# A change to a kernel

A Trainium2 kernel in Tile for eight cores. Each change is traced through the code before it is run; then its result is given, and at the end why.

## The inputs

From the reference program:

~~~python
kernel_name = 'mk_seq_postln_d1_jaxref_r8_ee2948'
_drawn_inputs = setup_float32
def setup_float32(seed: int=0):
    np.random.seed(seed)
    _w = jnp.asarray
    def _L0_attn_setup():
        import jax, jax.numpy as jnp
        import numpy as np
        D_MODEL = 128
        N_HEADS = 16
        SEQ_LEN = 256
        BATCH = 4
        D_HEAD = D_MODEL // N_HEADS
        key = jax.random.key(0)
        ks = jax.random.split(key, 5)
        s = 1.0 / np.sqrt(D_MODEL)
        x = jax.random.normal(ks[0], (BATCH, SEQ_LEN, D_MODEL), dtype=jnp.float32)
        W_qkv = jax.random.uniform(ks[1], (3 * D_MODEL, D_MODEL), jnp.float32, -s, s)
        b_qkv = jax.random.uniform(ks[2], (3 * D_MODEL,), jnp.float32, -s, s)
        W_o = jax.random.uniform(ks[3], (D_MODEL, D_MODEL), jnp.float32, -s, s)
        b_o = jax.random.uniform(ks[4], (D_MODEL,), jnp.float32, -s, s)
        return {'x': x, 'W_qkv': W_qkv, 'b_qkv': b_qkv, 'W_o': W_o, 'b_o': b_o}
    _L0_attn_in = _L0_attn_setup()
    def _L0_ffn_setup():
        import jax, jax.numpy as jnp
        import numpy as np
        B, T, D = (2, 256, 128)
        DCD = 512
        RET = 128
        NEXP = 512
        NKEYS = 64
        H = 4
        KPH = 8
        key = jax.random.key(0)
        ks = jax.random.split(key, 10)
        s = lambda k, shape, scale: jax.random.normal(k, shape, jnp.float32) * scale
        return {'hidden_states': jax.random.normal(ks[0], (B, T, D), jnp.float32), 'Wg': s(ks[1], (D, DCD), 0.02), 'bg': jnp.zeros((DCD,), jnp.float32), 'Wu': s(ks[2], (D, DCD), 0.02), 'bu': jnp.zeros((DCD,), jnp.float32), 'Wd': s(ks[3], (DCD, D), 0.02), 'bd': jnp.zeros((D,), jnp.float32), 'Wq': s(ks[4], (D, RET * H), 0.02), 'keys': s(ks[5], (H, NKEYS, 2, RET // 2), 0.02), 'down_embed': s(ks[6], (NEXP, D), 0.02), 'up_embed': s(ks[7], (NEXP, D), 0.02)}
    _L0_ffn_in = _L0_ffn_setup()
    _d = {'L0_attn_x': _L0_attn_in['x'], 'L0_attn_W_qkv': _L0_attn_in['W_qkv'], 'L0_attn_b_qkv': _L0_attn_in['b_qkv'], 'L0_attn_W_o': _L0_attn_in['W_o'], 'L0_attn_b_o': _L0_attn_in['b_o'], 'L0_ffn_Wg': _L0_ffn_in['Wg'], 'L0_ffn_bg': _L0_ffn_in['bg'], 'L0_ffn_Wu': _L0_ffn_in['Wu'], 'L0_ffn_bu': _L0_ffn_in['bu'], 'L0_ffn_Wd': _L0_ffn_in['Wd'], 'L0_ffn_bd': _L0_ffn_in['bd'], 'L0_ffn_Wq': _L0_ffn_in['Wq'], 'L0_ffn_keys': _L0_ffn_in['keys'], 'L0_ffn_down_embed': _L0_ffn_in['down_embed'], 'L0_ffn_up_embed': _L0_ffn_in['up_embed']}
    _x0 = _d['L0_attn_x']
    _d['L0_attn_x'] = jax.random.normal(jax.random.fold_in(jax.random.key(0), 1), (4, 1024, 128), dtype=_x0.dtype)
    del _x0
    return _d
def setup_float32(seed=0):
    import zlib
    import numpy as np
    out = dict(_drawn_inputs(seed))
    spreads = {'L0_ffn_bg': (0.0, 0.8), 'L0_ffn_bu': (0.0, 0.8), 'L0_ffn_bd': (0.0, 0.1)}
    factors = {'L0_ffn_Wg': 4.416,
     'L0_ffn_Wu': 4.35,
     'L0_ffn_Wd': 3.949,
     'L0_ffn_Wq': 8.0,
     'L0_ffn_keys': 8.0,
     'L0_ffn_down_embed': 7.049,
     'L0_ffn_up_embed': 7.42}
    for name, (base, spread) in spreads.items():
        noise = np.random.default_rng([zlib.crc32(name.encode()), seed]).standard_normal(out[name].shape)
        drawn = base * np.exp(spread * noise) if base else spread * noise
        out[name] = jnp.asarray(drawn.astype(out[name].dtype))
    for name, factor in factors.items():
        out[name] = (out[name] * factor).astype(out[name].dtype)
    return out
def setup_inputs():
    return {k: jnp.asarray(v).astype(jnp.bfloat16) for k, v in setup_float32(0).items()}
~~~

## The kernel

This version passes the check below.

~~~python
import ml_dtypes
import numpy as np
from concourse import bass, mybir
from concourse.replica_groups import get_cc_xor_peer_info
ACT = mybir.ActivationFunctionType
ALU = mybir.AluOpType
AX = mybir.AxisListType
ENG = mybir.EngineType
BF = mybir.dt.bfloat16
F32 = mybir.dt.float32
I32 = mybir.dt.int32
NEG = -1.0e30
EPS = 1e-5
SAFE = 50.0
RT8 = float(1.0 / np.sqrt(8.0))
def input_shard_spec():
    return {"L0_attn_x": (("core_a", "core_b"), None, None)}
def kernel(tc, ins, outs):
    nc = tc.nc
    x = ins["L0_attn_x"]
    out = outs[0]
    bf = ml_dtypes.bfloat16
    k_ = np.arange(128)[:, None]
    i_ = np.arange(64)[None, :]
    q_ = np.arange(128)[:, None]
    c_ = np.arange(256)[None, :]
    eye_d = nc.inline_tensor(np.eye(128, dtype=bf), name="eye_c")
    cmask = np.stack(
        [
            np.concatenate([np.where(k_ <= 2 * i_ + hf, 0.0, NEG), np.where(c_ <= 2 * q_ + hf, 0.0, NEG)], axis=1)
            for hf in (0, 1)
        ]
    ).astype(bf)
    cmask_d = nc.inline_tensor(cmask, name="cmask_c")
    p_ = np.arange(128)[:, None]
    fc = np.concatenate(
        [
            ((p_ % 32) // 8 == np.arange(4)[None, :]),
            (p_ // 8 == np.arange(16)[None, :]),
            (p_ == np.arange(16)[None, :]),
        ],
        axis=1,
    ).astype(np.float32)
    fc_d = nc.inline_tensor(fc, name="fc_c")
    with (
        tc.sbuf_pool(name="const", bufs=1) as cp,
        tc.sbuf_pool(name="work", bufs=2) as wp,
        tc.sbuf_pool(name="pp", bufs=4) as pp,
        tc.sbuf_pool(name="psl", bufs=2) as psl,
        tc.psum_pool(name="ps_s", bufs=2) as ps_s,
        tc.psum_pool(name="ps_o", bufs=1) as ps_o,
        tc.psum_pool(name="ps_m", bufs=3) as ps_m,
    ):
        half_sp = nc.sync.partition_id() & 1
        half_pe = nc.tensor.partition_id() & 1
        half_pool = nc.gpsimd.partition_id() & 1
        def mm(shape, dt=F32):
            t = ps_m.tile([128, 512], F32, name="mm", tag="mm")
            v = t[:] if dt == F32 else t[:].bitcast(dt)
            return v[: shape[0], : shape[1]]
        ident = cp.tile([128, 128], BF, name="ident")
        wqkv = cp.tile([128, 3, 128], BF, name="wqkv")
        xn = cp.tile([128, 4, 2, 128], BF, name="xn")
        cm = cp.tile([128, 320], BF, name="cm")
        fct = cp.tile([128, 36], F32, name="fct")
        bqkv = cp.tile([128, 3], BF, name="bqkv")
        rows = cp.tile([128, 1280], BF, name="rows")
        va = cp.tile([128, 8, 16, 9], BF, name="va")
        pz = [cp.tile([128, 16, 128], BF, name=f"pz{t}") for t in range(2)]
        ones = cp.tile([128, 128], BF, name="ones")
        mhalf = cp.tile([128, 1], F32, name="mhalf")
        warm = cp.tile([128, 1], F32, name="warm")
        xr = x[0].rearrange("(c p two) d -> p c two d", two=2, p=128)
        nc.sync.dma_start(out=xn[:, 0:1], in_=xr[:, 0:1])
        nc.scalar.dma_start(out=ident[:], in_=eye_d[:, :])
        nc.scalar.dma_start(out=wqkv[:], in_=ins["L0_attn_W_qkv"][:, :].rearrange("(a p) d -> p a d", p=128))
        with nc.allow_non_contiguous_dma(reason="bias columns"):
            nc.sync.dma_start(out=bqkv[:], in_=ins["L0_attn_b_qkv"][:].rearrange("(a p) -> p a", p=128))
        nc.sync.dma_start(out=fct[:], in_=fc_d[:, :])
        nc.sync.dma_start(out=cm[:, 0:64], in_=cmask_d[bass.ds(half_sp, 1), :, 0:64].rearrange("o p d -> (o p) d"))
        nc.sync.dma_start(out=xn[:, 1:4], in_=xr[:, 1:4])
        jm = fct[:, 0:4]
        hm = fct[:, 4:20]
        r16 = fct[:, 20:36]
        wqm = cp.tile([128, 576], BF, name="wqm")
        nc.vector.memset(wqm[:].bitcast(F32), 0.0)
        nc.vector.memset(mhalf[:], -0.5)
        nc.scalar.activation(warm[:], mhalf[:], ACT.Exp)
        nc.gpsimd.memset(va[:, :, :, 8], 1.0)
        nc.gpsimd.memset(pz[0][:, :, 0:64], 0.0)
        nc.gpsimd.memset(rows[:].bitcast(F32), 0.0)
        nc.gpsimd.memset(ones[:], 1.0)
        nc.gpsimd.memset(pz[1][:, :, 0:64], 0.0)
        wo = cp.tile([128, 128], BF, name="wo")
        nc.sync.dma_start(out=wo[:], in_=ins["L0_attn_W_o"][:, :])
        wq = cp.tile([128, 4, 2, 64], BF, name="wq")
        for p in range(2):
            nc.sync.dma_start(
                out=wq[:, :, p, :], in_=ins["L0_ffn_Wq"][:, p * 256 : (p + 1) * 256].rearrange("d (h n) -> d h n", h=4)
            )
        keys = cp.tile([128, 2, 128], BF, name="keys")
        nc.sync.dma_start(
            out=keys[:],
            in_=ins["L0_ffn_keys"][:, :, :, :].rearrange("h k p n -> (h k) (p n)").rearrange("(a q) n -> q a n", q=128),
        )
        de = cp.tile([128, 4, 128], BF, name="de")
        nc.sync.dma_start(out=de[:], in_=ins["L0_ffn_down_embed"][:, :].rearrange("(c p) d -> p c d", p=128))
        nc.sync.dma_start(out=rows[0:1, 1152:1280], in_=ins["L0_attn_b_o"][None, :])
        wg = cp.tile([128, 512], BF, name="wg")
        nc.sync.dma_start(out=wg[:], in_=ins["L0_ffn_Wg"][:, :])
        nc.sync.dma_start(out=rows[0:1, 0:512], in_=ins["L0_ffn_bg"][None, :])
        wu = cp.tile([128, 512], BF, name="wu")
        nc.sync.dma_start(out=wu[:], in_=ins["L0_ffn_Wu"][:, :])
        nc.sync.dma_start(out=rows[0:1, 512:1024], in_=ins["L0_ffn_bu"][None, :])
        wd = cp.tile([128, 4, 128], BF, name="wd")
        nc.sync.dma_start(out=wd[:], in_=ins["L0_ffn_Wd"][:, :].rearrange("(c p) d -> p c d", p=128))
        ue = cp.tile([128, 4, 128], BF, name="ue")
        nc.sync.dma_start(out=ue[:], in_=ins["L0_ffn_up_embed"][:, :].rearrange("(c p) d -> p c d", p=128))
        nc.sync.dma_start(out=rows[0:1, 1024:1152], in_=ins["L0_ffn_bd"][None, :])
        nc.sync.dma_start(out=cm[:, 64:320], in_=cmask_d[bass.ds(half_sp, 1), :, 64:320].rearrange("o p d -> (o p) d"))
        wT = cp.tile([128, 256], BF, name="wT")
        wqT1 = cp.tile([128, 128], BF, name="wqT1")
        bqf = cp.tile([128, 3], F32, name="bqf")
        bqm = cp.tile([128, 4], F32, name="bqm")
        xT = cp.tile([128, 1024], BF, name="xT")
        qT = cp.tile([128, 512], BF, name="qT")
        kT = cp.tile([128, 1024], BF, name="kT")
        qm = cp.tile([128, 4, 512], BF, name="qm")
        xq = cp.tile([128, 4, 128], BF, name="xq")
        def transpose_x(c):
            px = mm([128, 256], BF)
            for e in range(2):
                nc.tensor.transpose(px[:, e * 128 : (e + 1) * 128], xn[:, c, e, :], ident[:])
            nc.scalar.copy(
                xT[:, c * 256 : (c + 1) * 256].rearrange("d (p e) -> d p e", e=2),
                px.rearrange("d (e p) -> d p e", e=2),
            )
        def my_tokens(c, n):
            v = xT[:, c * 256 : (c + n) * 256].rearrange("d (i two) -> d i two", two=2)
            return v[:, :, bass.ds(half_pe, 1)].rearrange("d i o -> d (i o)")
        def project_k(c):
            cs = slice(c * 256, (c + 1) * 256)
            pk = mm([128, 256])
            nc.tensor.matmul(pk, lhsT=wT[:, 0:128], rhs=xT[:, cs], start=True, stop=True)
            nc.scalar.activation(kT[:, cs], pk, ACT.Identity, bias=bqf[:, 1:2])
        def project_q(c):
            pq = mm([128, 512])
            for j in range(4):
                nc.tensor.matmul(
                    pq[:, j * 128 : (j + 1) * 128],
                    lhsT=wqm[:, j * 136 : j * 136 + 128],
                    rhs=my_tokens(c, 1),
                    start=True,
                    stop=True,
                )
            nc.vector.tensor_tensor(
                qm[:, :, c * 128 : (c + 1) * 128],
                pq.rearrange("p (j q) -> p j q", j=4),
                bqm[:, :, None].to_broadcast([128, 4, 128]),
                op=ALU.add,
            )
        def project_v(c):
            pv = mm([128, 256])
            for a in range(2):
                cs = slice(c * 256 + a * 128, c * 256 + (a + 1) * 128)
                nc.tensor.matmul(
                    pv[:, a * 128 : (a + 1) * 128], lhsT=xT[:, cs], rhs=wT[:, 128:256], start=True, stop=True
                )
            nc.vector.tensor_copy(
                va[:, 2 * c : 2 * (c + 1), :, 0:8], pv.rearrange("p (a h d) -> p a h d", h=16, d=8)
            )
        def first_block():
            transpose_x(0)
            pw = mm([128, 384], BF)
            for a in range(3):
                nc.tensor.transpose(pw[:, a * 128 : (a + 1) * 128], wqkv[:, a, :], ident[:])
            nc.vector.tensor_copy(
                wqm[:].rearrange("x (j r) -> x j r", r=144)[:, :, 0:128].rearrange("x j (g k) -> x j g k", k=32)[:, :, :, 0:8],
                pw[:, 0:128].rearrange("x (g j k) -> x j g k", j=4, k=8),
            )
            nc.vector.tensor_copy(wT[:], pw[:, 128:384])
            nc.vector.tensor_copy(wqT1[:], pw[:, 0:128])
            nc.vector.tensor_copy(bqf[:], bqkv[:])
            nc.vector.tensor_tensor(bqm[:], jm, bqf[:, 0:1].to_broadcast([128, 4]), op=ALU.mult)
            project_q(0)
            project_k(0)
        def more_blocks():
            project_v(0)
            yield
            for c in range(1, 4):
                transpose_x(c)
                yield
                project_k(c)
                yield
                project_q(c)
                yield
                project_v(c)
                yield
        nc.gpsimd.tensor_copy(xq[:], xn[:, :, bass.ds(half_pool, 1), :].rearrange("p c o d -> p (c o) d"))
        onslow = cp.tile([128, 4, 128], BF, name="onslow")
        restm = cp.tile([128, 128], BF, name="restm")
        o_tiles = {}
        def scores(t, kt, hh, negm=None):
            s = ps_s.tile([128, 2, 512], F32, name="s", tag="s")
            diag, diag2 = kt == 2 * t, kt == 2 * t + 1
            more = negm is not None
            for b in range(2):
                g = 2 * hh + b
                lo = t * 128 + (64 if diag2 else 0)
                w = 64 if diag2 else 128
                nc.tensor.matmul(
                    s[:, b, 0 : 4 * w].rearrange("p (j q) -> p j q", j=4),
                    lhsT=kT[32 * g : 32 * g + 32, kt * 128 : (kt + 1) * 128],
                    rhs=qm[32 * g : 32 * g + 32, :, lo : lo + w],
                    start=True,
                    stop=not (diag or diag2 or more),
                    skip_group_check=True,
                )
            for b in range(2):
                g = 2 * hh + b
                w = 64 if diag2 else 128
                sv = s[:, b, 0 : 4 * w].rearrange("p (j q) -> p j q", j=4)
                if more:
                    nc.tensor.matmul(
                        sv,
                        lhsT=ones[:],
                        rhs=negm[:, 4 * g : 4 * g + 4, 128 - w : 128],
                        start=False,
                        stop=not (diag or diag2),
                        skip_group_check=True,
                    )
                if diag or diag2:
                    nc.tensor.matmul(
                        sv[:, :, 0:64],
                        lhsT=ident[:],
                        rhs=cm[:, None, 0:64].to_broadcast([128, 4, 64]),
                        start=False,
                        stop=True,
                        skip_group_check=True,
                    )
            if diag2:
                p = pz[t % 2][:, 8 * hh : 8 * hh + 8, :]
                nc.scalar.activation(
                    p[:, :, 64:128].rearrange("p (b j) q -> p b j q", b=2),
                    s[:, :, 0:256].rearrange("p b (j q) -> p b j q", j=4),
                    ACT.Exp,
                    scale=RT8,
                )
            else:
                pt_ = (psl if more else pp).tile([128, 8, 128], BF, name="p", tag="p")
                p = pt_[:]
                nc.scalar.activation(p.rearrange("p h q -> p (h q)"), s[:].rearrange("p b q -> p (b q)"), ACT.Exp, scale=RT8)
            return p
        def values(t, kt, hh, p):
            if kt == 0 and hh == 0:
                o_tiles[t] = ps_o.tile([128, 16, 9], F32, name="o_ps")
            o_ps = o_tiles[t]
            for h in range(8):
                nc.tensor.matmul(
                    o_ps[:, hh * 8 + h, :],
                    lhsT=p[:, h, :],
                    rhs=va[:, kt, hh * 8 + h, :],
                    start=kt == 0 and hh == 0 and h == 0,
                    stop=kt == 2 * t + 1 and hh == 1 and h == 7,
                    skip_group_check=True,
                )
        def normalise(t, on):
            o_ps = o_tiles[t]
            rec = wp.tile([128, 16], F32, name="rec")
            nc.vector.reciprocal(rec[:], o_ps[:, :, 8])
            nc.vector.tensor_tensor(
                on.rearrange("p (h d) -> p h d", h=16),
                o_ps[:, :, 0:8],
                rec[:, :, None].to_broadcast([128, 16, 8]),
                op=ALU.mult,
            )
        sqq = cp.tile([128, 12, 128], BF, name="sqq")
        hmb = cp.tile([128, 16], BF, name="hmb")
        nq = cp.tile([128, 2, 16], BF, name="nq")
        n2 = cp.tile([16, 2], F32, name="n2")
        n3 = cp.tile([16, 1], F32, name="n3")
        good = cp.tile([128, 1], BF, name="good")
        bad = cp.tile([128, 1], I32, name="bad")
        def bound():
            pq = mm([128, 512])
            nc.tensor.matmul(pq, lhsT=wqT1[:], rhs=my_tokens(0, 4), start=True, stop=True)
            nc.vector.tensor_scalar(qT[:], pq, bqf[:, 0:1], None, op0=ALU.add)
            nc.gpsimd.tensor_tensor(sqq[:, 0:4].rearrange("p a b -> p (a b)"), qT[:], qT[:], op=ALU.mult)
            nc.gpsimd.tensor_tensor(sqq[:, 4:12].rearrange("p a b -> p (a b)"), kT[:], kT[:], op=ALU.mult)
            yield
            yield
            yield
            yield
            pn2 = mm([128, 192])
            for a in range(12):
                nc.tensor.matmul(pn2[:, a * 16 : (a + 1) * 16], lhsT=sqq[:, a, :], rhs=hmb[:], start=True, stop=True)
            nc.vector.tensor_reduce(
                nq[:, 0], pn2[:, 0:64].rearrange("p (a h) -> p h a", h=16), axis=AX.X, op=ALU.max
            )
            nc.vector.tensor_reduce(
                nq[:, 1], pn2[:, 64:192].rearrange("p (a h) -> p h a", h=16), axis=AX.X, op=ALU.max
            )
            yield
            pn3 = mm([16, 256], BF)
            for a in range(2):
                nc.tensor.transpose(pn3[:, a * 128 : (a + 1) * 128], nq[:, a], ident[:])
            nc.vector.tensor_reduce(n2[:], pn3.rearrange("p (a t) -> p a t", a=2), axis=AX.X, op=ALU.max)
            nc.vector.tensor_tensor(n3[:], n2[:, 0:1], n2[:, 1:2], op=ALU.mult)
            nc.vector.tensor_scalar(good[0:16], n3[:], 8.0 * SAFE * SAFE, None, op0=ALU.is_le)
            yield
            pgd = mm([128, 1])
            nc.tensor.matmul(pgd, lhsT=ones[:], rhs=good[:], start=True, stop=True)
            nc.vector.tensor_scalar(bad[:], pgd, 15.5, None, op0=ALU.is_lt)
            yield
        def slow_attention():
            for t in range(4):
                nk = 256 * (t + 1)
                m2 = wp.tile([128, 2, 16], F32, name="m2")
                for h in range(16):
                    g, j = h // 4, h % 4
                    for c in range(0, nk, 512):
                        n = min(512, nk - c)
                        s = ps_s.tile([128, 2, 512], F32, name="s", tag="s")
                        last = c + n == nk
                        nc.tensor.matmul(
                            s[:, 0, 0:n],
                            lhsT=qm[32 * g : 32 * g + 32, j, t * 128 : (t + 1) * 128],
                            rhs=kT[32 * g : 32 * g + 32, c : c + n],
                            start=True,
                            stop=not last,
                            skip_group_check=True,
                        )
                        if last:
                            nc.tensor.matmul(
                                s[:, 0, n - 256 : n],
                                lhsT=ident[:],
                                rhs=cm[:, 64:320],
                                start=False,
                                stop=True,
                                skip_group_check=True,
                            )
                        nc.vector.tensor_reduce(m2[:, c // 512, h : h + 1], s[:, 0, 0:n], axis=AX.X, op=ALU.max)
                nm = wp.tile([128, 16], BF, name="nm")
                if nk > 512:
                    nc.vector.tensor_tensor(m2[:, 0, :], m2[:, 0, :], m2[:, 1, :], op=ALU.max)
                nc.vector.tensor_scalar(nm[:], m2[:, 0, :], -1.0, None, op0=ALU.mult)
                pn = mm([16, 128], BF)
                nc.tensor.transpose(pn, nm[:], ident[:])
                negm = wp.tile([128, 16, 128], BF, name="negm")
                nc.vector.memset(negm[:].rearrange("p a b -> p (a b)").bitcast(F32), 0.0)
                for h in range(16):
                    nc.vector.tensor_scalar(negm[0:16, h, :], pn, r16[0:16, h : h + 1], None, op0=ALU.mult)
                for kt in range(2 * t + 2):
                    for hh in range(2):
                        values(t, kt, hh, scores(t, kt, hh, negm))
                normalise(t, onslow[:, t, :])
        woT = cp.tile([128, 128], BF, name="woT")
        wqT = cp.tile([128, 4, 128], BF, name="wqT")
        kbd = cp.tile([128, 4, 2, 64], BF, name="kbd")
        wsim = cp.tile([128, 4, 2, 64], BF, name="wsim")
        deT = cp.tile([128, 512], BF, name="deT")
        wdh = cp.tile([128, 4, 128], BF, name="wdh")
        ueh = cp.tile([128, 4, 128], BF, name="ueh")
        every = cp.tile([128, 4, 8, 128], BF, name="every")
        def weights():
            p1 = mm([128, 128], BF)
            nc.tensor.transpose(p1, wo[:], ident[:])
            nc.vector.tensor_copy(woT[:], p1)
            yield
            pb = mm([1, 128])
            nc.tensor.matmul(pb, lhsT=bqkv[:, 2:3], rhs=woT[:], start=True, stop=True)
            nc.vector.tensor_tensor(rows[0:1, 1152:1280], pb, rows[0:1, 1152:1280], op=ALU.add)
            yield
            p1 = mm([128, 512], BF)
            for h in range(4):
                nc.tensor.transpose(
                    p1[:, h * 128 : (h + 1) * 128], wq[:, h].rearrange("d p n -> d (p n)"), ident[:]
                )
            nc.vector.tensor_copy(wqT[:], p1.rearrange("p (a b) -> p a b", a=4))
            yield
            p1 = mm([128, 256], BF)
            for a in range(2):
                nc.tensor.transpose(p1[:, a * 128 : (a + 1) * 128], keys[:, a, :], ident[:])
            for p in range(2):
                nc.vector.tensor_copy(
                    kbd[64 * p : 64 * p + 64, :, p, :],
                    p1[64 * p : 64 * p + 64, :].rearrange("n (h k) -> n h k", h=4),
                )
            yield
            p1 = mm([128, 512])
            for h in range(4):
                nc.tensor.matmul(
                    p1[:, h * 128 : (h + 1) * 128],
                    lhsT=wqT[:, h, :],
                    rhs=kbd[:, h, :, :].rearrange("n p k -> n (p k)"),
                    start=True,
                    stop=True,
                )
            nc.vector.tensor_copy(wsim[:].rearrange("p a b c -> p (a b c)"), p1)
            yield
            p1 = mm([128, 512], BF)
            for c in range(4):
                nc.tensor.transpose(p1[:, c * 128 : (c + 1) * 128], de[:, c, :], ident[:])
            nc.vector.tensor_copy(deT[:], p1)
            yield
        def ln_stats(r):
            st = wp.tile([128, 6], F32, name="st")
            nc.vector.bn_stats(st[:], r)
            mv = wp.tile([128, 2], F32, name="mv")
            nc.vector.bn_aggr(mv[:], st[:])
            ve = wp.tile([128, 1], F32, name="ve")
            nc.vector.tensor_scalar(ve[:], mv[:, 1:2], EPS, None, op0=ALU.add)
            rs = wp.tile([128, 1], F32, name="rs")
            nc.gpsimd.tensor_tensor(rs[:], ve[:], mhalf[:], op=ALU.pow)
            return mv, rs
        def ln_apply(r, o, mv, rs):
            nc.vector.tensor_scalar(o, r, mv[:, 0:1], rs[:], op0=ALU.subtract, op1=ALU.mult)
        def ffn(t, on):
            tail = t == 3
            nc.vector.copy_predicated(on, bad[:].to_broadcast([128, 128]), onslow[:, t, :])
            p1 = mm([128, 128], BF)
            nc.tensor.transpose(p1, on, ident[:])
            oT = wp.tile([128, 128], BF, name="oT")
            nc.vector.tensor_copy(oT[:], p1)
            yield
            p2 = mm([128, 128])
            nc.tensor.matmul(p2, lhsT=ones[:], rhs=rows[:, 1152:1280], start=True, stop=False)
            nc.tensor.matmul(p2, lhsT=ident[:], rhs=xq[:, t, :], start=False, stop=False)
            nc.tensor.matmul(p2, lhsT=oT[:], rhs=woT[:], start=False, stop=True)
            mv, rs = ln_stats(p2)
            yield
            hb = wp.tile([128, 128], BF, name="hb")
            ln_apply(p2, hb[:], mv, rs)
            yield
            p1 = mm([128, 128], BF)
            nc.tensor.transpose(p1, hb[:], ident[:])
            hT = wp.tile([128, 128], BF, name="hT")
            nc.vector.tensor_copy(hT[:], p1)
            yield
            p1 = mm([128, 512])
            nc.tensor.matmul(p1, lhsT=hT[:], rhs=wsim[:].rearrange("p a b c -> p (a b c)"), start=True, stop=True)
            sim = wp.tile([128, 4, 2, 64], F32, name="sim")
            nc.scalar.copy(sim[:].rearrange("p a b c -> p (a b c)"), p1)
            mx = wp.tile([128, 4, 2, 8], F32, name="mx")
            for h in range(4):
                for p in range(2):
                    nc.vector.max(mx[:, h, p, :], sim[:, h, p, :])
            z = wp.tile([128, 4, 88], F32, name="z")
            e = wp.tile([128, 4, 88], F32, name="e")
            nc.gpsimd.tensor_tensor(
                z[:, :, 24:88], sim[:, :, 1, :], mx[:, :, 1, 0:1].to_broadcast([128, 4, 64]), op=ALU.subtract
            )
            nc.gpsimd.tensor_tensor(
                z[:, :, 0:8], sim[:, :, 0, 0:8], mx[:, :, 0, 0:1].to_broadcast([128, 4, 8]), op=ALU.subtract
            )
            nc.vector.tensor_tensor(
                z[:, :, 8:24].rearrange("p h (a k) -> p h a k", a=2),
                mx[:],
                mx[:, :, :, 0:1].to_broadcast([128, 4, 2, 8]),
                op=ALU.subtract,
            )
            if not tail:
                yield
            pg = mm([128, 512])
            for c in range(4):
                cs = slice(c * 128, (c + 1) * 128)
                nc.tensor.matmul(pg[:, cs], lhsT=rows[:, cs], rhs=ones[:], start=True, stop=False)
                nc.tensor.matmul(pg[:, cs], lhsT=wg[:, cs], rhs=hT[:], start=False, stop=True)
            tg = wp.tile([128, 512], BF, name="tg")
            nc.scalar.activation(tg[:], pg, ACT.Tanh, scale=0.5)
            ag = wp.tile([128, 512], BF, name="ag")
            nc.vector.scalar_tensor_tensor(ag[:], in0=tg[:], scalar=1.0, in1=pg, op0=ALU.add, op1=ALU.mult)
            if not tail:
                yield
            nc.scalar.activation(e[:], z[:], ACT.Exp)
            pr = wp.tile([128, 4, 8, 8], F32, name="pr")
            nc.vector.tensor_tensor(
                pr[:],
                e[:, :, 8:16, None].to_broadcast([128, 4, 8, 8]),
                e[:, :, None, 16:24].to_broadcast([128, 4, 8, 8]),
                op=ALU.mult,
            )
            top = wp.tile([128, 4, 8], F32, name="top")
            for h in range(4):
                nc.vector.max(top[:, h, :], pr[:, h, :, :])
            ee = wp.tile([128, 4, 8, 64], F32, name="ee")
            for h in range(3 if tail else 4):
                nc.gpsimd.tensor_tensor(
                    ee[:, h],
                    e[:, h, 0:8, None].to_broadcast([128, 8, 64]),
                    e[:, h, None, 24:88].to_broadcast([128, 8, 64]),
                    op=ALU.mult,
                )
            if tail:
                for i in range(8):
                    nc.scalar.activation(ee[:, 3, i, :], e[:, 3, 24:88], ACT.Copy, scale=e[:, 3, i : i + 1])
            zs = wp.tile([128, 4], F32, name="zs")
            nc.vector.tensor_reduce(zs[:], top[:], axis=AX.X, op=ALU.add)
            rz = wp.tile([128, 4], F32, name="rz")
            nc.vector.reciprocal(rz[:], zs[:])
            if not tail:
                yield
            pu = mm([128, 512])
            for c in range(4):
                cs = slice(c * 128, (c + 1) * 128)
                nc.tensor.matmul(
                    pu[:, cs], lhsT=rows[:, 512 + c * 128 : 512 + (c + 1) * 128], rhs=ones[:], start=True, stop=False
                )
                nc.tensor.matmul(pu[:, cs], lhsT=wu[:, cs], rhs=hT[:], start=False, stop=True)
            au = wp.tile([128, 512], BF, name="au")
            nc.vector.tensor_tensor(au[:], ag[:], pu, op=ALU.mult)
            if not tail:
                yield
            pe = mm([128, 512])
            for c in range(4):
                cs = slice(c * 128, (c + 1) * 128)
                nc.tensor.matmul(pe[:, cs], lhsT=deT[:, cs], rhs=hT[:], start=True, stop=True)
            te = wp.tile([128, 512], BF, name="te")
            nc.scalar.activation(te[:], pe, ACT.Tanh, scale=0.5)
            ph = wp.tile([128, 4, 512], BF, name="ph")
            sp = wp.tile([128, 4], F32, name="sp")
            def select(h):
                eh = ee[:, h].rearrange("p i j -> p (i j)")
                nc.vector.scalar_tensor_tensor(
                    ph[:, h, :],
                    in0=eh,
                    scalar=top[:, h, 7:8],
                    in1=eh,
                    op0=ALU.is_ge,
                    op1=ALU.mult,
                    accum_out=sp[:, h : h + 1],
                )
            if tail:
                select(0)
                select(1)
            ae = wp.tile([128, 512], BF, name="ae")
            nc.vector.scalar_tensor_tensor(ae[:], in0=te[:], scalar=1.0, in1=pe, op0=ALU.add, op1=ALU.mult)
            if not tail:
                yield
            dg = wp.tile([128, 4, 128], BF, name="dg")
            for h in range(4):
                if tail:
                    nc.scalar.activation(dg[:, h, :], ident[:], ACT.Copy, scale=rz[:, h : h + 1])
                else:
                    nc.vector.tensor_scalar(dg[:, h, :], ident[:], rz[:, h : h + 1], None, op0=ALU.mult)
            if not tail:
                yield
                select(0)
                select(1)
                yield
            select(2)
            select(3)
            st = wp.tile([128, 1], F32, name="st1")
            nc.vector.tensor_tensor(sp[:], sp[:], rz[:], op=ALU.mult)
            nc.vector.tensor_reduce(st[:], sp[:], axis=AX.X, op=ALU.add)
            nc.vector.tensor_scalar(restm[:, 127:128], st[:], -1.0, 4.0, op0=ALU.mult, op1=ALU.add)
            if not tail:
                yield
            pt = mm([128, 512])
            for c in range(4):
                cs = slice(c * 128, (c + 1) * 128)
                for h in range(4):
                    nc.tensor.matmul(
                        pt[:, cs],
                        lhsT=ph[:, h, cs],
                        rhs=dg[:, h, :],
                        start=h == 0,
                        stop=h == 3 and c < 3,
                    )
                if c == 3:
                    nc.tensor.matmul(pt[:, cs], lhsT=restm[:], rhs=ident[:], start=False, stop=True)
            ce = wp.tile([128, 512], BF, name="ce")
            nc.vector.tensor_tensor(ce[:], ae[:], pt, op=ALU.mult)
            if not tail:
                yield
            py = mm([128, 128])
            nc.tensor.matmul(py, lhsT=ones[:], rhs=rows[:, 1024:1152], start=True, stop=False)
            nc.tensor.matmul(py, lhsT=ident[:], rhs=hb[:], start=False, stop=False)
            for c in range(4):
                nc.tensor.matmul(py, lhsT=au[:, c * 128 : (c + 1) * 128], rhs=wdh[:, c, :], start=False, stop=False)
            for c in range(4):
                nc.tensor.matmul(py, lhsT=ce[:, c * 128 : (c + 1) * 128], rhs=ueh[:, c, :], start=False, stop=c == 3)
            mv, rs = ln_stats(py)
            yield
            ln_apply(py, every[:, t, 0, :], mv, rs)
            yield
        def send(t, cc):
            sem = cc.sems[t]
            if t == 0:
                cc.wait_entry_barrier(synchronizes=[every[:, :, 1:8, :]])
            for arm in tc.SwitchCoreId([ENG.Pool], n=128):
                r = arm.logical % 8
                if r == 0:
                    cc.wait_inc(sem, 80, acquire=[every[:, t, 1:8, :]])
                else:
                    peer = get_cc_xor_peer_info(arm.logical, r)
                    cc.remote_dma(
                        every[:, t, r, :],
                        every[:, t, 0, :],
                        remote_sem=sem,
                        pid=peer.peer_pid,
                        routing_id=peer.peer_routing_id,
                        dma_engine_mask=peer.peer_dma_mask,
                    )
            ov = out[:, t * 256 : (t + 1) * 256, :].rearrange("b (p two) d -> p b (two d)", two=2)
            nc.sync.dma_start(out=ov, in_=every[:, t].rearrange("p (b two) d -> p b (two d)", two=2))
        def background():
            yield from more_blocks()
            yield from bound()
            yield from weights()
        with tc.manual_schedule(engines={ENG.PE, ENG.Activation, ENG.DVE}):
            first_block()
            nc.vector.memset(good[:], 0.0)
            nc.gpsimd.tensor_copy(hmb[:], hm)
            nc.gpsimd.memset(kbd[:].rearrange("p a b c -> p (a b c)").bitcast(F32), 0.0)
            nc.gpsimd.memset(onslow[:].rearrange("p a b -> p (a b)").bitcast(F32), 0.0)
            nc.gpsimd.memset(restm[:].bitcast(F32), 0.0)
            nc.gpsimd.tensor_scalar(wdh[:], wd[:], 0.5, 0.0, op0=ALU.mult, op1=ALU.add)
            nc.gpsimd.tensor_scalar(ueh[:], ue[:], 0.5, 0.0, op0=ALU.mult, op1=ALU.add)
            nc.gpsimd.memset(every[:].rearrange("p a b c -> p (a b c)").bitcast(F32), 0.0)
            with tc.collective(replica_groups=[list(range(8))], shared_outs=[every[:]], sems=4) as cc:
                gens = [background()]
                units = [(t, kt, hh) for t in range(4) for kt in range(2 * t + 2) for hh in range(2)]
                pend = []
                ons = {}
                def work(t):
                    yield from ffn(t, ons[t][:])
                    send(t, cc)
                    yield
                def advance():
                    while gens:
                        try:
                            next(gens[0])
                            return
                        except StopIteration:
                            gens.pop(0)
                def flush():
                    u, p = pend.pop(0)
                    values(*u, p)
                    t, kt, hh = u
                    if kt == 2 * t + 1 and hh == 1:
                        on = wp.tile([128, 128], BF, name="on", bufs=3)
                        normalise(t, on[:])
                        ons[t] = on
                        if t == 1:
                            while gens:
                                advance()
                            flag = nc.values_load(
                                bad[0:1, 0:1], engines=(ENG.PE, ENG.Activation, ENG.DVE), min_val=0, max_val=1
                            )
                            with tc.If(flag > 0):
                                slow_attention()
                            gens.append(work(0))
                        if t >= 1:
                            gens.append(work(t))
                for u in units:
                    pend.append((u, scores(*u)))
                    advance()
                    if len(pend) > 2:
                        flush()
                    advance()
                while pend:
                    flush()
                while gens:
                    advance()
~~~

## The check

Each version is built for the chip and then run in the instruction-level simulator with its race detector on. The run must end, and the outputs must be finite and agree with the reference within bounds. A version can fail by a data race, a semaphore race, a deadlock, NaN or inf, wrong values, a read of memory that it has not written, or a refusal by the build. The simulator fills memory that was never written with NaN and refuses most reads of bytes that still belong to an earlier tile. Tile gives a tile its slot at its first write; tiles of one tag take their slots in the order in which the code first writes them, while other ready work may be reordered; a deadlock over slots is found when the kernel is built.

## Change 1, to the kernel above

~~~diff
--- before.py
+++ after.py
@@ -185,8 +185,6 @@
             project_q(0)
             project_k(0)
         def more_blocks():
-            project_v(0)
-            yield
             for c in range(1, 4):
                 transpose_x(c)
                 yield
@@ -415,9 +413,10 @@
             return mv, rs
         def ln_apply(r, o, mv, rs):
             nc.vector.tensor_scalar(o, r, mv[:, 0:1], rs[:], op0=ALU.subtract, op1=ALU.mult)
-        def ffn(t, on):
+        def ffn(t, on, guard):
             tail = t == 3
-            nc.vector.copy_predicated(on, bad[:].to_broadcast([128, 128]), onslow[:, t, :])
+            if guard:
+                nc.vector.copy_predicated(on, bad[:].to_broadcast([128, 128]), onslow[:, t, :])
             p1 = mm([128, 128], BF)
             nc.tensor.transpose(p1, on, ident[:])
             oT = wp.tile([128, 128], BF, name="oT")
@@ -542,7 +541,7 @@
                 if tail:
                     nc.scalar.activation(dg[:, h, :], ident[:], ACT.Copy, scale=rz[:, h : h + 1])
                 else:
-                    nc.vector.tensor_scalar(dg[:, h, :], ident[:], rz[:, h : h + 1], None, op0=ALU.mult)
+                    nc.gpsimd.tensor_scalar(dg[:, h, :], ident[:], rz[:, h : h + 1], 0.0, op0=ALU.mult, op1=ALU.add)
             if not tail:
                 yield
                 select(0)
@@ -604,62 +603,61 @@
                     )
             ov = out[:, t * 256 : (t + 1) * 256, :].rearrange("b (p two) d -> p b (two d)", two=2)
             nc.sync.dma_start(out=ov, in_=every[:, t].rearrange("p (b two) d -> p b (two d)", two=2))
-        def background():
-            yield from more_blocks()
-            yield from bound()
-            yield from weights()
-        with tc.manual_schedule(engines={ENG.PE, ENG.Activation, ENG.DVE}):
-            first_block()
-            nc.vector.memset(good[:], 0.0)
-            nc.gpsimd.tensor_copy(hmb[:], hm)
-            nc.gpsimd.memset(kbd[:].rearrange("p a b c -> p (a b c)").bitcast(F32), 0.0)
-            nc.gpsimd.memset(onslow[:].rearrange("p a b -> p (a b)").bitcast(F32), 0.0)
-            nc.gpsimd.memset(restm[:].bitcast(F32), 0.0)
-            nc.gpsimd.tensor_scalar(wdh[:], wd[:], 0.5, 0.0, op0=ALU.mult, op1=ALU.add)
-            nc.gpsimd.tensor_scalar(ueh[:], ue[:], 0.5, 0.0, op0=ALU.mult, op1=ALU.add)
-            nc.gpsimd.memset(every[:].rearrange("p a b c -> p (a b c)").bitcast(F32), 0.0)
-            with tc.collective(replica_groups=[list(range(8))], shared_outs=[every[:]], sems=4) as cc:
-                gens = [background()]
-                units = [(t, kt, hh) for t in range(4) for kt in range(2 * t + 2) for hh in range(2)]
-                pend = []
-                ons = {}
-                def work(t):
-                    yield from ffn(t, ons[t][:])
+        def run(gen):
+            for _ in gen:
+                pass
+        first_block()
+        nc.vector.memset(good[:], 0.0)
+        nc.gpsimd.tensor_copy(hmb[:], hm)
+        nc.gpsimd.memset(kbd[:].rearrange("p a b c -> p (a b c)").bitcast(F32), 0.0)
+        nc.gpsimd.memset(onslow[:].rearrange("p a b -> p (a b)").bitcast(F32), 0.0)
+        nc.gpsimd.memset(restm[:].bitcast(F32), 0.0)
+        nc.gpsimd.tensor_scalar(wdh[:], wd[:], 0.5, 0.0, op0=ALU.mult, op1=ALU.add)
+        nc.gpsimd.tensor_scalar(ueh[:], ue[:], 0.5, 0.0, op0=ALU.mult, op1=ALU.add)
+        nc.gpsimd.memset(every[:].rearrange("p a b c -> p (a b c)").bitcast(F32), 0.0)
+        with tc.collective(replica_groups=[list(range(8))], shared_outs=[every[:]], sems=4) as cc:
+            units = [(t, kt, hh) for t in range(4) for kt in range(2 * t + 2) for hh in range(2)]
+            pend = []
+            def finish_tile(t):
+                on = wp.tile([128, 128], BF, name="on")
+                normalise(t, on[:])
+                if t < 2:
+                    run(ffn(t, on[:], False))
+                    return
+                if t == 2:
+                    flag = nc.values_load(
+                        bad[0:1, 0:1],
+                        engines=(ENG.PE, ENG.Activation, ENG.DVE, ENG.Pool),
+                        min_val=0,
+                        max_val=1,
+                    )
+                    with tc.If(flag > 0):
+                        slow_attention()
+                        for i in range(2):
+                            run(ffn(i, onslow[:, i, :], False))
+                run(ffn(t, on[:], True))
+                if t == 2:
+                    for i in range(3):
+                        send(i, cc)
+                else:
                     send(t, cc)
-                    yield
-                def advance():
-                    while gens:
-                        try:
-                            next(gens[0])
-                            return
-                        except StopIteration:
-                            gens.pop(0)
-                def flush():
-                    u, p = pend.pop(0)
-                    values(*u, p)
-                    t, kt, hh = u
-                    if kt == 2 * t + 1 and hh == 1:
-                        on = wp.tile([128, 128], BF, name="on", bufs=3)
-                        normalise(t, on[:])
-                        ons[t] = on
-                        if t == 1:
-                            while gens:
-                                advance()
-                            flag = nc.values_load(
-                                bad[0:1, 0:1], engines=(ENG.PE, ENG.Activation, ENG.DVE), min_val=0, max_val=1
-                            )
-                            with tc.If(flag > 0):
-                                slow_attention()
-                            gens.append(work(0))
-                        if t >= 1:
-                            gens.append(work(t))
-                for u in units:
-                    pend.append((u, scores(*u)))
-                    advance()
-                    if len(pend) > 2:
-                        flush()
-                    advance()
-                while pend:
+            def flush():
+                u, p = pend.pop(0)
+                values(*u, p)
+                t, kt, hh = u
+                if kt == 2 * t + 1 and hh == 1:
+                    finish_tile(t)
+            for n, u in enumerate(units):
+                if n == 4:
+                    run(more_blocks())
+                if n == 8:
+                    run(weights())
+                if n == 24:
+                    run(bound())
+                pend.append((u, scores(*u)))
+                if n == 0:
+                    project_v(0)
+                if len(pend) > 2:
                     flush()
-                while gens:
-                    advance()
+            while pend:
+                flush()
~~~

### Trace

1. The hunks in diff order.
 - `more_blocks` loses `project_v(0)` and its yield (mm tag, `va[:, 0:2]`).
 - `ffn` takes `guard`, which makes `copy_predicated` on `on`, `bad` and `onslow` optional.
 - `dg[:, h, :]` for t < 3 moves from DVE to Pool, with a second op `add 0.0`.
 - `background`, `work`, `advance` and `manual_schedule` go. `run`, `finish_tile` and a new unit loop come in.
 - `on` loses `bufs=3` and takes the wp default of 2.
 - `values_load` gains Pool. The If body gains two `ffn` calls on `onslow`.
 - Sends 0, 1 and 2 move after ffn(2).
 - `more_blocks`, `weights` and `bound` run at n == 4, 8 and 24, and `project_v(0)` at n == 0.

2. Unit numbering. `units` holds 2*(2t+2) entries for each t. That gives n 0..3 for t=0, n 4..11 for t=1, n 12..23 for t=2 and n 24..39 for t=3. The loop appends one unit, then flushes one if `len(pend) > 2`. At n=0 the length is 1, at n=1 it is 2, and at n=2 it is 3, so unit 0 is flushed. From then on unit n-2 is flushed at n.

3. Does `values` find its `va`? Unit 0 is flushed at n=2 and reads `va[:, 0, ...]`. `project_v(0)` at n=0 writes `va[:, 0:2, :, 0:8]`, and the Pool memset `va[:, :, :, 8]` writes the ninth column. For t=0, kt is 0 or 1, so both indices are inside 0:2. Unit 4, (1,0,0), is scored at n=4 after `run(more_blocks())`, which has written xT, kT, qm and va for c = 1..3. This place holds.

4. Do the scores before n=4 need more than block 0? t=0 reads `kT[.., kt*128 : ...]` up to column 256 and `qm[.., 0:128]`. `project_k(0)` and `project_q(0)` in `first_block` write exactly those. That closes.

5. When does the first `finish_tile` run? Tile 0 ends at kt=1, hh=1, which is unit 3. By step 2, unit 3 is flushed at n=5. `flush` calls `finish_tile(0)`, which makes `on`, normalises it and executes `run(ffn(0, on[:], False))` to exhaustion, because `run` iterates the whole generator.

6. Which tiles does `ffn(0)` read, and who has written them by n=5?
 - `oT`: written inside ffn.
 - `rows[:, 1152:1280]`: Pool memset plus the `b_o` DMA. The DVE add of `pb` is in `weights()`.
 - `xq`: Pool copy, early.
 - `woT`: its only writer is `nc.vector.tensor_copy(woT[:], p1)` in `weights()`.
 - `wsim`: its only writer is in `weights()`.
 - `deT`: its only writer is in `weights()`.
 - `wdh`, `ueh`: Pool, before the loop.

7. When does `weights()` run? The line is `if n == 8: run(weights())`, three trips after n=5. No other call exists, since `background` is removed. In the earlier version `work(0)` was appended only at `t == 1`, after the `advance()` calls of the loop had run `background` to its end, weights included. That order is what placed `woT` before its reader, and it went with the removed block.

8. Could scheduling repair the order? Dependencies are recorded as the code emits accesses. The matmul `nc.tensor.matmul(p2, lhsT=oT[:], rhs=woT[:], ...)` of ffn(0) is emitted before any write to `woT`, so it carries no read-after-write edge. The later copy becomes a write after that read, so it is ordered behind the matmul. Reordering other ready work therefore cannot put the write first. `woT` is also a fresh tile of the bufs=1 pool `cp`, and it has no memset. A tile gets its slot at its first write, so at this read it has neither slot nor data. The access is to memory never written.

9. Is that reached on every run? Yes. n=5 is a Python trip of the build, with no condition on `bad`. The same holds for `wsim` (`rhs=wsim[:]...`) and `deT` further along ffn(0). The missing `pb` add would also leave tile 0 with b_o alone instead of b_o plus the folded V bias, but that lies behind the first read.

10. The remaining tiles. Unit 11, (1,3,1), is flushed at n=13, after weights at n=8, so ffn(1) is fed. Unit 23 is flushed at n=25, after `bound()` at n=24 has written `bad`. The `values_load` and the guarded `copy_predicated` of tiles 2 and 3 thus follow a writer. `bound` reads this core's tokens from all four blocks of xT and all of kT, complete since n=4, and `hmb` and `good` are written before the loop.

11. `dg` on Pool: `ident`, `rz` and `dg` are all SBUF, so the Trainium skill's GPSIMD rule against PSUM access is not met. The immediate 0.0 leaves the product unchanged. `wdh` is already scaled in the same form.

12. The If body: `slow_attention` takes `ps_o` once per t. At n=25, pend holds units 24 and 25, whose values have not begun, so no live `o_ps` is held. Their p tiles come from `pp` while the slow path uses `psl`. The `pz` tiles are not held by (3,0,*). ffn(0) and ffn(1) on `onslow` overwrite `every[:, i, 0, :]`, and the sends come after the If, so no send precedes its data.

13. `on` with two slots: on(0)'s last read is ffn(0)'s transpose, which finishes before on(2) is written. PSUM: `s` takes 2 slots of 2 banks, `o_ps` one and mm three, 8 in all and unchanged. Sends still go in order 0, 1, 2, 3, with the entry barrier at t == 0 and one semaphore per t.

14. Weighing. Steps 10 to 13 close. Steps 5 to 8 leave a certain fault: ffn(0) is emitted at n=5 and its three weight operands are first written at n=8. The first of them met is `woT` in the p2 matmul. It should show as a read of a never-written tile, ahead of any NaN in an output or any wrong bias.

Verdict before the run: it reads memory that it has not written, or goes out of bounds (chance of passing: 3 in 100).

### Result

The version read memory that it had not written, or went out of bounds.

~~~text
concourse.bass_interp.WorkerFailure: Worker process crashed during simulation: 1 (exit code 1), 2 (exit code 1), 3 (exit code 1), 4 (exit code 1), 5 (exit code 1), 6 (exit code 1), 7 (exit code 1), 8 (exit code 1)
Worker 1 raised RuntimeError: Attempt to read data for sbuf tensor woT_191 (id: 46) accessed memory that's uninitialized
(The other workers' errors are in this exception's `raised`, and on stderr.)
~~~

## Why change 1 failed

Another version passed the same check. Against the failing version:

~~~diff
--- before.py
+++ after.py
@@ -650,7 +650,7 @@
             for n, u in enumerate(units):
                 if n == 4:
                     run(more_blocks())
-                if n == 8:
+                if n == 5:
                     run(weights())
                 if n == 24:
                     run(bound())
~~~

The message names `woT_191`: SBUF read while uninitialized. Flushing starts at n=2, so unit n-2 is flushed at trip n, and unit 3, the last of t=0, at n=5. There `finish_tile(0)` executes `run(ffn(0, on[:], False))`, which emits `nc.tensor.matmul(p2, lhsT=oT[:], rhs=woT[:], start=False, stop=True)`. The only writer of `woT` is `nc.vector.tensor_copy(woT[:], p1)` in `weights()`, and the failing version calls that at `if n == 8:`. The deciding rule is Tile's: dependencies follow the order in which the code emits accesses, so the later copy is ordered after the read. `wsim`, `deT` and the folded bias in `rows[0:1, 1152:1280]` are late in the same way.

In the first kernel the `advance()` calls of the unit loop had finished `background()`, weights included, before `gens.append(work(0))`; the rewrite removed that order.

Hunk 1 changes 8 to 5. `run(weights())` stands before the `flush()` of the same trip, so every operand is written before `ffn(0)` reads it. This is a cure, since it adds the missing read-after-write order.

A chip would be harmed too, by the code: tile 0 would multiply by whatever bytes those tiles held, and its result would be sent unless the body of `tc.If(flag > 0)` ran and computed tile 0 again. Not run on a chip.

The trace in hindsight. The forecast was right. Steps 5 to 8 decided it: unit 3 is flushed at n=5, `woT` has its sole writer in `weights()`, and that runs at n=8. The result confirms step 14's first-met operand, `woT`. Step 8's remark that the tile "has neither slot nor data" went further than needed: the message shows only that the bytes were uninitialized. The missing bias addition of step 9 is real, and the passing version does not have it, since `weights()` now precedes `ffn(0)`. That version's pass also supports the closings of steps 10 to 13 in the simulator; whether the path inside `tc.If(flag > 0)` was taken is not shown.

To carry over. When interleaved generators are replaced by calls at fixed loop trips, compute the trip at which the delayed flush first runs each consumer, and check that every weight tile it reads has its only writer called earlier in the code.
